# A change to a kernel

A Trainium2 kernel in raw Bass. Each change is traced through the code before it is run; then its result is given, and at the end why.

## The inputs

From the reference program:

~~~python
kernel_name = 'mk_gnn_resnorm_d2_gnn_r8_e57a64'
~~~

The reference program's inputs, by name, type and shape:

~~~text
x: float32 [12500, 64]
src: int32 [400000]
dst: int32 [400000]
L0_gnn_W1: float32 [128, 64]
L0_gnn_b1: float32 [64]
L0_gnn_W2: float32 [64, 64]
L0_gnn_b2: float32 [64]
L1_gnn_W: float32 [64, 256]
L1_gnn_att_src: float32 [1, 4, 64]
L1_gnn_att_dst: float32 [1, 4, 64]
L1_gnn_bias: float32 [64]
~~~

## The kernel

This version passes the check below. Parts that the changes do not touch are left out, as marked.

~~~python
import concourse.bass as bass
from concourse import mybir
from contextlib import ExitStack
N, E, D, H = 12500, 400000, 64, 4
P = 128
NB = -(-N // P)
LAST = N - (NB - 1) * P
TG = 8
GE = TG * P
GS = 8
TS = TG * GS
NT = E // P
NG = -(-E // GE)
NS = -(-NG // GS)
G = NS * GS
T = G * TG
EP = T * P
XW = D + 1 + H
UW = H * (D + 1)
YW = UW + H + 1
BIG = 2.0 ** 100
STEPS = G + NB - 1
AHEAD = 2 * GS - 1
PAST = AHEAD + 1
BF = 3 * D
PADNODE = 1000000
NC = -(-NT // P)
RL = NT - (NC - 1) * P
NU = -(-NC // 4)
NCH = 7
BC = NB // NCH
PAIRS = NB // 2
FOURS = -(-NB // 4)
XCUT = [0, 32, 64, NB]
QCUT = [0, 32, 64, 80, NB]
EPS = 1e-5
def build(nc, x, src, dst, W1, b1, W2, b2, W, att_src, att_dst, bias, out, q_dram, x_dram, srcT_dram,
          dstT_dram, dst_dram):
    f32, i32, bf16 = mybir.dt.float32, mybir.dt.int32, mybir.dt.bfloat16
    ALU, ACT, AX = mybir.AluOpType, mybir.ActivationFunctionType, mybir.AxisListType
    ds = bass.ds
    ctx = ExitStack()
    with ctx:
        def sb(name, shape, dt=f32):
            return ctx.enter_context(nc.sbuf_tensor(name, shape, dt))
        def sem(name):
            return ctx.enter_context(nc.semaphore(name))
        state = sb("state", [P, NB * UW])
        big = sb("big", [P, 2 * TS * XW + NB * XW])
        x1 = big[:, 2 * TS * XW:].rearrange("p (b d) -> p b d", d=XW)
        Mx = x1[:, :, D + 1:XW]
        S = sb("S", [P, 5 * TG, P], bf16)
        ST = sb("ST", [P, TG, P], bf16)
        Y = sb("Y", [P, TG, YW])
        rowD = sb("rowD", [32, GE], i32)
        rowX = sb("rowX", [P, GE + 1])
        rowR = rowX[0:32, :]
        rowA = sb("rowA", [P, GE])
        rowF = rowA[0:32, :]
        idx = sb("idx", [P, 2, TS], i32)
        dstc = sb("dstc", [P, 2, TS])
        edgeM = sb("edgeM", [P, 2 * TS, H])
        edgeE = sb("edgeE", [P, 2 * TS, H + 1])
# ... lines 64 to 93 left out
        wf = max_flat[:, 0:2 * D].rearrange("p (a d) -> p a d", a=2)
# ... lines 95 to 100 left out
        pu = ctx.enter_context(nc.psum_tensor("pu", [P, 2 * 512], f32))
        ps = [ctx.enter_context(nc.psum_tensor(f"ps{i}", [P, 512], f32)) for i in range(6)]
# ... lines 103 to 109 left out
        g0r = big[:, 0:TS * BF].bitcast(bf16).rearrange("p (t d) -> p t d", d=BF)
        g1 = big[:, 0:2 * TS * XW].rearrange("p (t d) -> p t d", d=XW)
        h1 = Yf[:, 0:TG * D].rearrange("p (t d) -> p t d", d=D)
        az1 = Yf[:, TG * D:2 * TG * D].rearrange("p (t d) -> p t d", d=D)
        az2 = Yf[:, 2 * TG * D:3 * TG * D]
        h2 = ps[1][:, :]
        h2p = rowX[:, 0:3 * TG * D // 2].bitcast(bf16).rearrange("p (k c) -> p k c", k=3)
        h1T = rowA[:, 0:4 * P].rearrange("p (t e) -> p t e", e=P)
        Sf = S[:, 3 * TG:5 * TG, :].rearrange("p t n -> p (t n)").bitcast(f32).rearrange("p (t n) -> p t n", n=P)
        rows_i = big[:, 0:NC * P].bitcast(i32)
        rows_f = big[:, NC * P:2 * NC * P]
        srcT = big[:, 2 * NC * P:2 * NC * P + T].bitcast(i32)
        dstT = big[:, 2 * NC * P + T:2 * NC * P + 2 * T]
        ln_t = [big[:, c * BC * D:(c + 1) * BC * D].rearrange("p (b d) -> p b d", d=D) for c in range(2)]
        spare = 2 * NC * P + 2 * T
        stT = [big[0:D + 1, spare + 4 * P * k:spare + 4 * P * (k + 1)] for k in range(2)]
        res = [big[:, spare + 4 * P * k:spare + 4 * P * (k + 1)] for k in range(2, 4)]
        xT = [rowA[:, 0:BC // 2 * P], rowX[:, 0:BC // 2 * P]]
        o2 = [Yf[:, k * 512:(k + 1) * 512] for k in range(4)]
        names = "idb b2 b2in load clr wf pad cst idn b_ld bt rows_in rf rt rc q_out t_out d_out".split()
        s = {n: sem("s_" + n) for n in names}
        idx_in = [sem("idx_in0"), sem("idx_in1")]
        dst_in = [sem("dst_in0"), sem("dst_in1")]
        gath = [sem(f"gath{p}") for p in range(2)]
        slot = [[sem(f"slot{p}{r}") for r in range(GS)] for p in range(2)]
        ready = sem("ready")
        row_in = sem("row_in")
        fredge_flatd = sem("fredge_flatd")
        gdone = sem("gdone")
        LAGS = [{"rel": 0, "S": 0, "stp": 0, "sts": 0, "z0": 0, "z1": 0, "az0": 0,
# ... lines 140 to 144 left out
        L = [{n: sem(f"l{l}_{n}") for n in LAGS[l]} for l in range(2)]
        class Turn:
            def __init__(self, eng, l, sn, r=0, b=0, tail=-1):
                self.eng, self.l, self.sn, self.r, self.b, self.tail = eng, l, sn, r, b, tail
                self.values = {}
            def has(self, lag):
                return lag > self.tail
            def after(self, stage, back):
                if back not in self.values:
                    value = self.sn + (PAST + 1 - back)
                    self.values[back] = value if isinstance(value, int) else self.eng.snap(value)
                self.eng.wait_ge(L[self.l][stage], self.values[back])
        class Past:
            def __init__(self, eng, name, n, top):
                self.eng, self.top = eng, top
                self.regs = [eng.alloc_register(f"{name}{j}") for j in range(n)]
                for x in self.regs:
                    eng.reg_mov(x, 0)
            def back(self, n):
                return self.eng.snap(self.regs[n - 1], min_val=0, max_val=self.top)
            def push(self, value):
                for a, b in zip(self.regs[::-1], self.regs[-2::-1]):
                    self.eng.reg_mov(a, b)
                self.eng.reg_mov(self.regs[0], value)
        def tails(eng, l, turn):
            for k in range(max(LAGS[l].values())):
                turn(Turn(eng, l, STEPS + k, tail=k))
        def prime(eng, l, names):
            for n in names.split():
                eng.sem_inc(L[l][n], PAST - LAGS[l][n])
        spl = sem("split")
        clean = sem("clean")
        dvs = sem("sg_chain")
        sgp, sgv = sem("sg_pe"), sem("sg_dve")
# ... lines 179 to 182 left out
        vch = sem("dve_chain")
# ... lines 184 to 190 left out
        def supers(eng, body):
            with eng.Fori(0, NS // 2) as q:
                body(q * 2, q, 0)
                body(q * 2 + 1, q, 1)
            if NS % 2:
                body(NS - 1, NS // 2, 0)
        def apart(eng):
            eng.sem_inc(idle, 1)
        class Walk:
            def __init__(self, eng, name):
                self.eng = eng
                self.first, self.last, self.ahead = [eng.alloc_register(f"{name}_{x}") for x in ("first", "last", "ahead")]
                eng.reg_mov(self.first, 0)
                eng.reg_mov(self.last, self.block(AHEAD + 1))
                eng.reg_mov(self.ahead, 0)
            def block(self, at):
                return self.eng.value_load(Bt[0:1, ds(at, 1)], min_val=0, max_val=NB - 1)
            def steps(self, l, i, turn, arrive=None):
                eng = self.eng
                apart(eng)
# ... lines 211 to 224 left out
        def _(sp):
# ... lines 226 to 229 left out
            for k in range(3):
                top = min(XCUT[k + 1], NB - 1)
                sp.dma_start(x0[:, XCUT[k]:top, :], xr[:, XCUT[k]:top, :]).then_inc(x_in[k], 16)
            sp.wait_ge(s["clr"], 1)
            sp.dma_start(x0[0:LAST, NB - 1, :], x[(NB - 1) * P:N, :]).then_inc(x_in[2], 16)
            for h in range(2):
                sp.dma_start(w2d[h * D:(h + 1) * D, h * D:(h + 1) * D], W2[:, :]).then_inc(s["load"], 16)
            sp.dma_start(b2r[:, 0, 0:D], b2.rearrange("(a d) -> a d", a=1)).then_inc(s["load"], 16)
            for h in range(2):
                sp.dma_start(wsb[h * D:(h + 1) * D, :], W[:, :]).then_inc(s["load"], 16)
            sp.dma_start(biasb[:, :], bias.rearrange("(a d) -> a d", a=1).to_broadcast([P, D])).then_inc(s["load"], 16)
            sp.dma_start(attb[:, 0, :], att_src.rearrange("a h d -> a (h d)").to_broadcast([P, H * D])
                         ).then_inc(s["load"], 16)
            sp.dma_start(attb[:, 1, :], att_dst.rearrange("a h d -> a (h d)").to_broadcast([P, H * D])
                         ).then_inc(s["load"], 16)
            sp.dma_start(dst_dram[0:E].rearrange("(a c) -> a c", a=16),
                         dst.rearrange("(a c) -> a c", a=16)).then_inc(s["d_out"], 16)
            sp.wait_ge(s["pad"], 1)
            sp.dma_start(dst_dram[E:EP].rearrange("(a c) -> a c", a=2),
                         rowD[0:2, 0:(EP - E) // 2]).then_inc(s["d_out"], 16)
            def q_chunk(k):
                sp.wait_ge(tab0["v"], -(-QCUT[k + 1] // 4))
                sp.dma_start(q_dram.rearrange("(b p) d -> p b d", p=P)[:, QCUT[k]:QCUT[k + 1], :],
                             pq[:, 1, QCUT[k]:QCUT[k + 1], :, :].rearrange("p b k d -> p b (k d)")
                             ).then_inc(s["q_out"], 16)
            q_chunk(0)
            q_chunk(1)
            sp.wait_ge(s["rc"], NU)
            sp.dma_start(srcT_dram[:, :], srcT).then_inc(s["t_out"], 16)
            q_chunk(2)
            sp.wait_ge(s["b2"], 1)
            sp.dma_start(b2q[:, :], b2p[0:1, :, :]).then_inc(s["b2in"], 16)
            sp.wait_ge(s["rc"], 2 * NU)
            sp.dma_start(dstT_dram[:, :], dstT).then_inc(s["t_out"], 16)
            q_chunk(3)
            sp.wait_ge(s["t_out"], 32)
            def chunk(l, i, half):
                sp.wait_ge(gdone, i + (l * NS + 1))
                sp.dma_start(idx[:, half, :], srcT_dram[:, ds(i * TS, TS)]).then_inc(idx_in[half], 16)
                sp.wait_ge(fredge_flatd, i + (l * NS + 1))
                sp.dma_start(dstc[:, half, :], dstT_dram[:, ds(i * TS, TS)]).then_inc(dst_in[half], 16)
            def landed(q, half):
                apart(sp)
                for r in range(GS):
                    sp.wait_ge(slot[half][r], q * (16 * TG) + 16 * TG)
                    sp.sem_inc(ready, 1)
                sp.sem_inc(gdone, 1)
            for i in range(2):
                chunk(0, i, i)
            with sp.Fori(0, (NS - 2) // 2) as q:
                for half in range(2):
                    landed(q, half)
                    chunk(0, q * 2 + (half + 2), half)
            for i in range((NS - 2) // 2 * 2, NS):
                landed(i // 2, i % 2)
                if i + 2 < NS:
                    chunk(0, i + 2, i % 2)
            for c in range(NCH):
                sp.wait_ge(x1_ok, c + 1)
                sp.wait_ge(tab1["v"], c + 1)
                sp.dma_start(x_dram.rearrange("(b p) d -> p b d", p=P)[:, c * BC:(c + 1) * BC, :],
                             x1[:, c * BC:(c + 1) * BC, :]).then_inc(x_out, 16)
            def chunk1(i, q, half):
                chunk(1, i, half)
                sp.wait_ge(sgv, i * 4 + 1)
                for h in range(H):
                    sp.dma_start(rowD[h * GS:(h + 1) * GS, :],
                                 dst_dram[ds(i * (GS * GE), GS * GE)].rearrange("(g e) -> g e", g=GS)
                                 ).then_inc(row_in, 16)
            sp.wait_ge(s["d_out"], 32)
            supers(sp, chunk1)
            sp.wait_ge(L[1]["y1"], STEPS + PAST)
            for h in range(H):
                sp.dma_start(wf[(h % 2) * D:(h % 2 + 1) * D, h // 2, :], W[:, h * D:(h + 1) * D]
                             ).then_inc(s["wf"], 16)
            for c in range(NCH):
                sp.wait_ge(normed, NCH + c + 1)
                top = min((c + 1) * BC, NB - 1)
                sp.dma_start(out[c * BC * P:top * P, :].rearrange("(b p) d -> p b d", p=P),
# ... lines 309 to 312 left out
        def _(pool):
            nc.gpsimd.iota(iotaf[:, :], [[1, P]], base=0, channel_multiplier=0,
                           allow_small_or_imprecise_dtypes=True).then_inc(s["cst"], 1)
            nc.gpsimd.iota(blk[:, :], [[P, NB]], base=0, channel_multiplier=0,
                           allow_small_or_imprecise_dtypes=True).then_inc(s["cst"], 1)
            nc.gpsimd.memset(ident[:, :], 0.0).then_inc(s["idn"], 1)
            pool.wait_ge(s["idn"], 1)
            nc.gpsimd.affine_select(out=ident[:, :], in_=ident[:, :], compare_op=ALU.not_equal, fill=1.0,
                                    base=0, pattern=[[-1, P]], channel_multiplier=1).then_inc(s["idn"], 1)
            for l in range(2):
                if l == 0:
                    pool.wait_ge(s["q_out"], 16 * (len(QCUT) - 1))
                    pool.wait_ge(s["bt"], 2)
                    pool.wait_ge(s["t_out"], 32)
                else:
                    pool.wait_ge(x_out, 16 * NCH)
                def gathers(i, q, half):
                    n = q + 1 + (0 if l == 0 else (NS - NS // 2 if half == 0 else NS // 2))
                    pool.wait_ge(idx_in[half], n * 16)
                    def steps_before(r):
                        gone = pool.value_load(Bt[0:1, ds(i * GS + r, 1)], min_val=0, max_val=NB - 1)
                        return pool.snap(i * GS + gone + (r + PAST - AHEAD))
                    free = steps_before(0)
                    for r in range(GS):
                        pool.wait_ge(L[l]["y1" if l else "z1"], free)
                        apart(pool)
                        for t in range(r * TG, r * TG + TG):
                            o = (g1 if l else g0r)[:, half * TS + t, :]
                            nc.gpsimd.indirect_dma_start(
                                o, None, x_dram if l else q_dram,
                                bass.IndirectOffsetOnAxis(ap=idx[:, half, t:t + 1], axis=0)
                            ).then_inc(gath[half] if l else slot[half][r], 16)
                            if t % TG == TG - 1 and r < GS - 1:
                                free = steps_before(r + 1)
                supers(pool, gathers)
        @block.vector
        def _(dve):
            v = nc.vector
            count = [0]
            def link(ins):
                count[0] += 1
                ins.then_inc(vch, 1)
                dve.wait_ge(vch, count[0])
            link(v.memset(x0[:, NB - 1, :], 0.0))
            link(v.memset(onesb[:, :], 1.0))
            link(v.memset(w2d[:, :], 0.0))
            v.memset(w1[D:D + 1, D:2 * D], 0.0).then_inc(s["clr"], 1)
            v.memset(rowD[:, :], PADNODE).then_inc(s["pad"], 1)
            for k in range(2):
                link(v.memset(stT[k][D:D + 1, :], 1.0))
            link(v.memset(va2[:, :], 0.0))
            link(v.memset(S[:, :, :], 0.0))
            dve.sem_inc(sgv, 1)
            link(v.memset(srcT[:, NT:T], 0))
            link(v.memset(dstT[:, NT:T], float(PADNODE)))
            dve.wait_ge(s["b_ld"], 16)
            v.memset(Bt[0:1, 0:AHEAD], 0).then_inc(s["bt"], 1)
            link(v.tensor_scalar(Bt[0:1, AHEAD:AHEAD + NG], Bt[0:1, AHEAD:AHEAD + NG], 7, None, ALU.arith_shift_right))
            v.memset(Bt[0:1, AHEAD + NG:AHEAD + G + 2], NB - 1).then_inc(s["bt"], 1)
            dve.wait_ge(s["cst"], 2)
            dve.wait_ge(s["idn"], 2)
            link(v.tensor_copy(iotas[0][:, :], iotaf[:, :]))
            v.tensor_copy(identb[:, :], ident[:, :]).then_inc(s["idb"], 1)
            dve.wait_ge(w1_in, 48)
            v.tensor_tensor(w1[0:D, 0:D], w1[0:D, 0:D], w1[0:D, D:2 * D], ALU.subtract).then_inc(w1_ok, 1)
            def rows(k):
                dve.wait_ge(s["rows_in"], 32 * (k + 1))
                if k:
                    dve.wait_ge(s["rt"], NU)
                link(v.tensor_copy(rows_f[:, 0:(NC - 1) * P], rows_i[:, 0:(NC - 1) * P]))
                v.tensor_copy(rows_f[0:RL, (NC - 1) * P:NC * P],
                              rows_i[0:RL, (NC - 1) * P:NC * P]).then_inc(s["rf"], 1)
            def weights():
                dve.wait_ge(s["load"], 8 * 16)
                for k in range(2):
                    link(v.tensor_tensor(attb[:, k, :], attb[:, k, :], wsb[:, :], ALU.mult))
# ... lines 389 to 396 left out
                link(v.tensor_copy(b2p[:, 1, :], b2r[:, 1, :]))
                v.tensor_tensor(b2p[:, 2, :], b2r[:, 1, :], b2p[:, 1, :], ALU.subtract).then_inc(s["b2"], 1)
            def four(ap, n):
                return ap[:, 0:n * P].rearrange("p (b x d) -> p x b d", x=2, d=D)
# ... lines 401 to 419 left out
            def hv(ap, h):
                return ap[:, h * 4:(h + 1) * 4, :]
            def places(k, half):
                k.after("S", 1)
                v.tensor_scalar(rel[:, :], dstc[:, half, ds(k.r * TG, TG)], blk[:, ds(k.b, 1)], None,
                                ALU.subtract).then_inc(L[k.l]["rel"], 1)
            def onehot(k, buf):
                k.after("rel", 0)
                v.tensor_tensor(S[:, ds(buf, TG), :], iotas[k.l][:, :].unsqueeze(1).to_broadcast([P, TG, P]),
                                rel[:, :].unsqueeze(2).to_broadcast([P, TG, P]),
                                ALU.is_equal).then_inc(L[k.l]["S"], 1)
            blocks = Past(dve, "block", 4, NB - 1)
            def turn0(half):
                m = L[0]
                def turn(k):
                    if k.has(4):
                        k.after("U", 4)
                        k.after("acc", 5)
                        v.tensor_reduce(usum[:, :], ps[6][:, 0:BF].rearrange("p (k d) -> p d k", k=3),
                                        AX.X, ALU.add).then_inc(m["us"], 1)
                    if k.has(3):
                        k.after("mid", 3)
                        v.tensor_tensor(h2p[:, 2, :], h2, h2p[:, 1, :], ALU.subtract).then_inc(m["lo"], 1)
                    if k.has(0):
                        places(k, half)
                        onehot(k, (k.sn % 4) * TG)
                        k.peek()
                    elif k.has(3):
                        k.after("lo", 3)
                    if k.has(4):
                        b = blocks.back(4 - max(k.tail, 0))
                        k.after("us", 4)
                        v.tensor_tensor(x0[:, ds(b, 1), :], x0[:, ds(b, 1), :], usum[:, :].unsqueeze(1),
                                        ALU.add).then_inc(m["acc"], 1)
                    if k.has(1):
                        for h in range(2):
                            k.after(f"az{h}", 1)
                            v.tensor_tensor(hv(h1, h), ps[4 + h][:, 0:256].rearrange("p (t d) -> p t d", d=D),
                                            hv(az1, h), ALU.max).then_inc(m[f"h{h}"], 1)
                    if k.has(2):
                        k.after("az2", 2)
                        k.after("lo", 3)
                        v.tensor_tensor(h2, ps[7][:, :], az2, ALU.max).then_inc(m["h2"], 1)
                        k.after("hi", 2)
                        v.tensor_tensor(h2, h2, h2p[:, 0, :], ALU.subtract).then_inc(m["rest"], 1)
                    if k.has(0):
                        blocks.push(k.b)
                return turn
            walk0 = Walk(dve, "walk0")
            def steps0(i, q, half):
                dve.wait_ge(dst_in[half], (q + 1) * 16)
                walk0.steps(0, i, turn0(half))
                dve.sem_inc(fredge_flatd, 1)
            prime(dve, 0, "rel S h0 h1 h2 rest lo us acc")
            dve.sem_inc(fredge_flatd, 2)
            dve.wait_ge(s["rc"], 2 * NU)
            for n in (1, 2, 4, 5, 6, 7):
                link(v.memset(ps[n][:, :], 0.0))
            link(v.memset(rowX[:, :], 0.0))
            dve.wait_ge(s["b2in"], 16)
            link(v.memset(Y[:, :, :], 0.0))
            dve.sem_inc(clean, 1)
            supers(dve, steps0)
            tails(dve, 0, turn0(0))
            dve.wait_ge(L[0]["acc"], STEPS + PAST)
            prime(dve, 1, "y1")
            link(v.memset(x1[:, :, D:D + 1], 1.0))
            def chunk_of(ap, c):
                return ap[:, c * BC:(c + 1) * BC]
            def centre(y, c, base):
                mm = mean[:, c * BC:(c + 1) * BC]
                link(v.tensor_reduce(mm, y, AX.X, ALU.add))
                link(v.tensor_scalar(mm, mm, 1.0 / D, None, ALU.mult))
                v.tensor_tensor(y, y, mm.unsqueeze(2).to_broadcast([P, BC, D]), ALU.subtract).then_inc(centred, 1)
            def spreads(c, base):
                vv = var[:, c * BC:(c + 1) * BC]
                dve.wait_ge(squared, base + c + 1)
                link(v.tensor_reduce(vv, ln_t[c % 2], AX.X, ALU.add))
                v.tensor_scalar(vv, vv, 1.0 / D, EPS, ALU.mult, ALU.add).then_inc(spread, 1)
            def scale(y, c, base):
                vv = var[:, c * BC:(c + 1) * BC]
                dve.wait_ge(rooted, base + c + 1)
                link(v.reciprocal(vv, vv))
                v.tensor_tensor(y, y, vv.unsqueeze(2).to_broadcast([P, BC, D]), ALU.mult).then_inc(normed, 1)
            def logits(c):
                dve.wait_ge(tab1["m"], c + 1)
                po = ps[6 + c % 2][:, 0:BC * 2 * H].rearrange("p (b e) -> p b e", e=2 * H)
                v.tensor_copy(adst[:, c * BC:(c + 1) * BC, :], po[:, :, H:2 * H])
                v.tensor_copy(x1[:, c * BC:(c + 1) * BC, D + 1:XW], po[:, :, 0:H]).then_inc(tab1["v"], 1)
# ... lines 509 to 535 left out
            link(v.memset(ps[2][:, :], 0.0))
            link(v.memset(ps[6][:, :], 0.0))
            link(v.memset(ps[7][:, :], 0.0))
            link(v.memset(Y[:, :, :], 0.0))
            link(v.memset(mnew[:, :], 0.0))
            link(v.memset(warm[:, :], 0.0))
            link(v.memset(wb[:, :, :], 0.0))
            link(v.memset(Tm[:, :, :], 0.0))
            link(v.memset(ee[:, :, :], 1.0))
            prime(dve, 1, "rel S adx zz lz dw y0 nz nl np mnew dd old acc")
            dve.sem_inc(clean, 1)
            def maxima(i, q, half):
                def lk(n, ins):
                    ins.then_inc(dvs, 1)
                    dve.wait_ge(dvs, i * 8 + n)
                dve.wait_ge(gath[half], q * (16 * TS) + 16 * TS)
                dve.sem_inc(gdone, 1)
                gt = g1[:, half * TS:(half + 1) * TS, D + 1:XW].rearrange("p (g j) h -> p j h g", j=TG)
                for h in range(H):
                    a = v.tensor_copy(edgeA[:, :, h * GS:(h + 1) * GS], gt[:, :, h, :])
                a.then_inc(sgv, 1)
                dve.wait_ge(row_in, i * (16 * H) + 16 * H)
                lk(1, v.tensor_tensor(rowR[:, 1:GE], rowD[:, 1:GE], rowD[:, 0:GE - 1], ALU.not_equal))
                lk(2, v.tensor_scalar(rowR[:, 1:GE], rowR[:, 1:GE], -BIG, None, ALU.mult))
                dve.wait_ge(sgp, i * 2 + 1)
                for h in range(2):
                    lk(3 + h, v.tensor_tensor_scan(rowF[:, h * 512:h * 512 + 512],
                                                   rowR[:, h * 512:h * 512 + 512], ps[3 + h][0:32, :],
                                                   -BIG if h == 0 else rowF[:, 511:512], ALU.add, ALU.max))
                rowM = rowD[:, :].bitcast(f32)
                v.tensor_tensor_scan(rowM[:, ::-1], rowR[:, 1:GE + 1][:, ::-1], rowF[:, ::-1],
                                     -BIG, ALU.add, ALU.max).then_inc(sgv, 1)
                dve.wait_ge(sgv, i * 4 + 3)
                v.tensor_scalar(rowF[0:GS, :], rowR[0:GS, 1:GE + 1], -1.0, None, ALU.is_lt).then_inc(sgv, 1)
                dve.wait_ge(sgp, i * 2 + 2)
                own = ds(half * TS, TS)
                pm = ps[3][:, 0:TG * 32].rearrange("p (j h g) -> p j h g", j=TG, h=H)
                for h in range(H):
                    a = v.tensor_copy(edgeM[:, own, h].rearrange("p (g j) -> p j g", j=TG), pm[:, :, h, :])
                lk(5, a)
                fl = ps[3][:, 256:256 + TG * GS].rearrange("p (j g) -> p j g", j=TG)
                lk(6, v.tensor_copy(edgeE[:, own, H].rearrange("p (g j) -> p j g", j=TG), fl))
                lk(7, v.tensor_tensor(edgeE[:, own, 0:H], edgeM[:, own, :],
                                      edgeE[:, own, H:H + 1].to_broadcast([P, TS, H]), ALU.mult))
                lk(8, v.tensor_scalar(edgeE[:, own, H].rearrange("p (g j) -> p j g", j=TG), fl, BIG, None,
                                      ALU.mult))
                dve.sem_inc(sgv, 1)
            tiles = Past(dve, "tile", 3, 2 * TS - TG)
            blocks1 = Past(dve, "blk", 5, NB - 1)
            def weigh(k, h, at):
                k.after(f"U{h}", 4)
                rows = slice(h * 4, h * 4 + 4)
                v.tensor_tensor(Y[:, rows, 0:UW].rearrange("p t (h d) -> p t h d", h=H),
                                g1[:, ds(at + h * 4, 4), 0:D + 1].unsqueeze(2).to_broadcast([P, 4, H, D + 1]),
                                wb[:, rows, :].unsqueeze(3).to_broadcast([P, 4, H, D + 1]),
                                ALU.mult).then_inc(L[1][f"y{h}"], 1)
            def turn1(half):
                m = L[1]
                def turn(k):
# ... lines 595 to 608 left out
                    if k.has(5):
                        k.after("old", 5)
                        k.after("tm", 5)
                        v.tensor_tensor(ab, ab, Tm[:, :, :], ALU.add).then_inc(m["acc"], 1)
                    if k.has(2):
                        here = tiles.back(2 - t)
                        zf = zz[:, :, :, :].rearrange("p a t h -> p (a t h)")
                        k.after("ad", 2)
                        v.tensor_reduce(adx[:, :, :],
                                        ps[2][:, 0:TG * 3 * H].rearrange("p (t k h) -> p t h k", k=3, h=H),
                                        AX.X, ALU.add).then_inc(m["adx"], 1)
                    if k.has(4):
                        b = blocks1.back(4 - t)
# ... lines 622 to 624 left out
                        v.tensor_tensor(nz[:, 0:1, :], ends[:, UW:UW + H].unsqueeze(1), adst[:, ds(b, 1), :],
                                        ALU.add).then_inc(m["nz"], 1)
                    if k.has(2):
                        k.after("adx", 2)
# ... lines 629 to 635 left out
                    if k.has(2):
                        k.after("zz", 2)
                        v.scalar_tensor_tensor(lz[:, :, :, :].rearrange("p a t h -> p (a t h)"), zf, 0.2, zf,
                                               ALU.mult, ALU.max).then_inc(m["lz"], 1)
                    if k.has(4):
                        k.after("nl", 4)
                        v.scalar_tensor_tensor(nz[:, 2, :], ends[:, UW + H:YW].to_broadcast([P, H]), -BIG,
                                               nz[:, 1, :], ALU.add, ALU.add).then_inc(m["np"], 1)
                    if k.has(2):
                        k.after("lz", 2)
# ... lines 646 to 663 left out
            def steps1(i, q, half):
                maxima(i, q, half)
                dve.wait_ge(dst_in[half], (q + 1 + (NS - NS // 2 if half == 0 else NS // 2)) * 16)
                walk1.steps(1, i, turn1(half))
                dve.sem_inc(fredge_flatd, 1)
# ... lines 669 to 674 left out
            def heads(j):
                if j >= 4:
                    dve.wait_ge(fin["tp"], j - 3)
                v.tensor_tensor(o2[j % 4].rearrange("p (b h d) -> p b h d", b=2, h=H), acc[:, j * 2:j * 2 + 2, :, 0:D],
                                Mx[:, j * 2:j * 2 + 2, :].unsqueeze(3).to_broadcast([P, 2, H, D]), ALU.mult
                                ).then_inc(fin["st"], 1)
            def residual(g):
                n = min(8, NB - g * 8)
                dve.wait_ge(fin["m"], g * 4 + n // 2)
                v.tensor_tensor(x1[:, g * 8:g * 8 + n, 0:D], x1[:, g * 8:g * 8 + n, 0:D],
                                ps[6 + g % 2][:, 0:n * D].rearrange("p (b d) -> p b d", d=D), ALU.add
                                ).then_inc(fin["v"], 1)
# ... lines 687 to 702 left out
        def _(pe):
            t_ = nc.tensor
            pe.wait_ge(s["idn"], 2)
            def index_rows(k, q):
                pe.wait_ge(s["rf"], k + 1)
                u = k * NU + q
                if u >= 2:
                    pe.wait_ge(s["rc"], u - 1)
                for c in range(q * 4, min(q * 4 + 4, NC)):
                    n = P if c < NC - 1 else RL
                    last = t_.transpose(ps[u % 2][:, c % 4 * P:c % 4 * P + n], rows_f[0:n, c * P:c * P + P],
                                        ident[0:n, 0:n])
                last.then_inc(s["rt"], 1)
            for k in range(FOURS + 1):
                if k < FOURS:
                    if k * 4 in XCUT:
                        pe.wait_ge(x_in[XCUT.index(k * 4)], 32 if XCUT.index(k * 4) == 2 else 16)
                    if k >= 2:
                        pe.wait_ge(tab0["tc"], k - 1)
# ... lines 722 to 740 left out
            def transposes(k, buf):
                k.after("S", 0)
                k.after("sts", 1)
                hot = S[:, ds(buf, TG), :]
                o = ps[0][:, :].bitcast(bf16)
                for t in range(TG):
                    last = t_.transpose(o[:, t * P:t * P + P], hot[:, t, :], identb[:, :])
                last.then_inc(L[k.l]["stp"], 1)
            def turn0(half):
                m = L[0]
                def turn(k):
                    if k.has(3):
                        buf = ((k.sn + 1) % 4) * TG
                        hot = S[:, ds(buf, TG), :]
                        k.after("lo", 3)
                        k.after("us", 4)
                        for t in range(TG):
                            last = t_.matmul(ps[6][:, 0:BF].rearrange("p (k d) -> p k d", k=3), hot[:, t, :],
                                             h2p[:, :, t * D:t * D + D], start=(t == 0), stop=(t == TG - 1))
                        last.then_inc(m["U"], 1)
                    if k.has(0):
                        transposes(k, (k.sn % 4) * TG)
                    if k.has(1):
                        k.after("hts", 2)
                        for h in range(2):
                            k.after(f"h{h}", 1)
                            for j in range(2):
                                last = t_.transpose(ps[2][:, (h * 2 + j) * P:(h * 2 + j) * P + P],
                                                    h1[:, h * 4 + 2 * j:h * 4 + 2 * j + 2, :]
                                                    .rearrange("p t d -> p (t d)"), ident[:, :])
                        last.then_inc(m["htp"], 1)
                    if k.has(0):
                        k.after("sts", 0)
                        for h in range(2):
                            for j in range(3):
                                t_.matmul(ps[4 + h][:, 0:256], identb[:, :],
                                          g0[:, ds(k.r * TG + (half * TS + 4 * h), 4), j, :], start=(j == 0),
                                          stop=False, skip_group_check=True)
                            for t in range(4):
                                for j in range(3):
                                    last = t_.matmul(ps[4 + h][:, t * D:t * D + D], ST[:, h * 4 + t, :],
                                                     pq[:, 0, ds(k.b, 1), j, :], start=False,
                                                     stop=(t == 3 and j == 2), skip_group_check=True)
                            last.then_inc(m[f"z{h}"], 1)
                        k.peek()
                    if k.has(1):
                        k.after("h2", 2)
                        t_.matmul(ps[7][:, :], onesb[:, :], b2q[:, :], start=True, stop=False,
                                  skip_group_check=True)
                        k.after("hts", 1)
                        for j in range(4):
                            last = t_.matmul(ps[7][:, j * P:j * P + P], h1T[:, j, :], w2d[:, :], start=False,
                                             stop=(j == 3), skip_group_check=True)
                        last.then_inc(m["z2"], 1)
                return turn
            walk0 = Walk(pe, "pe_walk0")
            def steps0(i, q, half):
                walk0.steps(0, i, turn0(half), lambda g: pe.wait_ge(ready, g + 1))
# ... lines 799 to 839 left out
            def sums(k, h):
                k.after(f"sf{h}", 3)
                k.after(f"y{h}", 3)
                bank = pu[:, ds(((k.sn + 1) % 2) * 512, YW)]
                for t in range(h * 4, h * 4 + 4):
                    last = t_.matmul(bank, Sf[:, t, :], Y[:, t, :], start=(t == 0), stop=(t == 7))
                last.then_inc(L[1][f"U{h}"], 1)
# ... lines 847 to 871 left out
            def steps1(i, q, half):
                turns(i)
                walk1.steps(1, i, turn)
# ... lines 875 to 898 left out
        def _(act):
# ... lines 900 to 903 left out
            def rows(k):
                a = (src, dst)[k]
                if k:
                    act.wait_ge(s["rf"], 1)
                act.dma_start(rows_i[:, 0:(NC - 1) * P].rearrange("p (c e) -> p c e", e=P),
                              a[0:(NC - 1) * P * P].rearrange("(c p e) -> p c e", p=P, e=P)
                              ).then_inc(s["rows_in"], 16)
                act.dma_start(rows_i[0:RL, (NC - 1) * P:NC * P],
                              a[(NC - 1) * P * P:E].rearrange("(p e) -> p e", e=P)).then_inc(s["rows_in"], 16)
            def index_rows(k, q):
                act.wait_ge(s["rt"], k * NU + q + 1)
                n = min(4 * P, NT - q * 4 * P)
                a_.copy((srcT, dstT)[k][:, q * 4 * P:q * 4 * P + n], ps[(k * NU + q) % 2][:, 0:n]
                        ).then_inc(s["rc"], 1)
            def four(ap, n):
                return ap[:, 0:n * P].rearrange("p (b x d) -> p x b d", x=2, d=D)
            for k in range(FOURS + 2):
# ... lines 921 to 942 left out
                if 18 <= k < 18 + NU:
                    index_rows(1, k - 18)
            act.wait_ge(s["bt"], 2)
            def to_sbuf(k):
                k.after("stp", 0)
                a_.copy(ST[:, :, :], ps[0][:, :].bitcast(bf16).rearrange("p (t n) -> p t n", t=TG)
                        ).then_inc(L[k.l]["sts"], 1)
            def turn0(k):
                m = L[0]
                if k.has(0):
                    to_sbuf(k)
                if k.has(2):
                    k.after("U", 3)
                    k.after("h2", 2)
                    a_.copy(h2p[:, 0, :], h2).then_inc(m["hi"], 1)
                if k.has(1):
                    k.after("htp", 1)
                    a_.copy(h1T[:, :, :], ps[2][:, :].rearrange("p (t n) -> p t n", t=4)).then_inc(m["hts"], 1)
                if k.has(2):
                    k.after("rest", 2)
                    a_.copy(h2p[:, 1, :], h2).then_inc(m["mid"], 1)
                if k.has(0):
                    for h in range(2):
                        k.after(f"z{h}", 0)
                        a_.mul(az1[:, h * 4:h * 4 + 4, :],
                               ps[4 + h][:, 0:256].rearrange("p (t d) -> p t d", d=D), 0.01
                               ).then_inc(m[f"az{h}"], 1)
                        k.peek()
                if k.has(1):
                    k.after("z2", 1)
                    a_.mul(az2, ps[7][:, :], 0.01).then_inc(m["az2"], 1)
            walk0 = Walk(act, "act_walk0")
            def steps0(i, q, half):
                walk0.steps(0, i, turn0)
# ... lines 977 to 980 left out
            def square(y, c, base):
                act.wait_ge(centred, base + c + 1)
                if c >= 2:
                    act.wait_ge(spread, base + c - 1)
                a_.activation(ln_t[c % 2], y, ACT.Square).then_inc(squared, 1)
            def root(c, base):
                vv = var[:, c * BC:(c + 1) * BC]
                act.wait_ge(spread, base + c + 1)
                a_.activation(vv, vv, ACT.Sqrt).then_inc(rooted, 1)
# ... lines 990 to 1004 left out
            def ends(k, h, back):
                k.after(f"U{h}", back + 1)
                at = act_tiles.back(back - max(k.tail, 0))
                a_.copy(Y[:, h * 4:h * 4 + 4, UW:YW], edgeE[:, ds(at + h * 4, 4), :])
                a_.copy(Sf[:, h * 4:h * 4 + 4, :], S[:, ds(((k.sn + (3 - back)) % 3) * TG + 4 * h, 4), :]
                        ).then_inc(L[1][f"sf{h}"], 1)
            def turn1(half):
                m = L[1]
                def turn(k):
# ... lines 1014 to 1025 left out
                    if k.has(4):
                        k.after("dd", 4)
                        a_.activation(ee[:, :, :], dd[:, :, :], ACT.Exp).then_inc(m["e"], 1)
                        b = act_blocks.back(4 - max(k.tail, 0))
                        a_.copy(Mx[:, ds(b, 1), :], mnew[:, :].unsqueeze(1)).then_inc(m["mb"], 1)
                        k.after("e", 4)
                        for h in range(H):
# ... lines 1033 to 1042 left out
            def steps1(i, q, half):
                a_.activation(warm[:, 1:2], warm[:, 0:1], ACT.Exp)
                walk1.steps(1, i, turn1(half))
            prime(act, 1, "sts w sf0 sf1 e mb tm")
            act.wait_ge(clean, 2)
            act.wait_ge(sgv, 5)
            supers(act, steps1)
            tails(act, 1, turn1(0))
# ... lines 1051 to 1063 left out
_IN = ["x", "src", "dst", "L0_gnn_W1", "L0_gnn_b1", "L0_gnn_W2", "L0_gnn_b2", "L1_gnn_W", "L1_gnn_att_src",
       "L1_gnn_att_dst", "L1_gnn_bias"]
def kernel(**inputs):
# ... lines 1067 to 1070 left out
    nc = _bacc.Bacc("TRN2", target_bir_lowering=False, num_devices=1)
    f32, i32 = _mybir.dt.float32, _mybir.dt.int32
    arrays, args = {}, []
    for name in _IN:
        a = _np.ascontiguousarray(inputs[name])
        arrays["in_" + name] = a
        args.append(nc.dram_tensor("in_" + name, a.shape, _mybir.dt.from_np(a.dtype), kind="ExternalInput").ap())
    args.append(nc.dram_tensor("out_0", (N, D), f32, kind="ExternalOutput").ap())
    for name, shape, dt in (("q_dram", (NB * P, BF), _mybir.dt.bfloat16), ("x_dram", (NB * P, XW), f32),
                            ("srcT_dram", (P, T), i32), ("dstT_dram", (P, T), f32), ("dst_dram", (EP,), i32)):
        args.append(nc.dram_tensor(name, shape, dt, kind="Internal").ap())
    build(nc, *args)
    r = _run(nc, [arrays], core_ids=[0])
    return r.results[0]["out_0"]
~~~

## The check

Each version is built for the chip and then run in the instruction-level simulator with its race detector on. The run must end, and the outputs must be finite and agree with the reference within bounds. A version can fail by a data race, a semaphore race, a deadlock, NaN or inf, wrong values, a read of memory that it has not written, or a refusal by the build. The simulator fills memory that was never written with NaN and refuses most reads of bytes that still belong to an earlier tile.

## Change 1, to the kernel above

~~~diff
--- before.py
+++ after.py
@@ -35,7 +35,7 @@
 QCUT = [0, 32, 64, 80, NB]
 EPS = 1e-5
 def build(nc, x, src, dst, W1, b1, W2, b2, W, att_src, att_dst, bias, out, q_dram, x_dram, srcT_dram,
-          dstT_dram, dst_dram):
+          dstT_dram, flag_dram):
     f32, i32, bf16 = mybir.dt.float32, mybir.dt.int32, mybir.dt.bfloat16
     ALU, ACT, AX = mybir.AluOpType, mybir.ActivationFunctionType, mybir.AxisListType
     ds = bass.ds
@@ -116,6 +116,8 @@
         h2p = rowX[:, 0:3 * TG * D // 2].bitcast(bf16).rearrange("p (k c) -> p k c", k=3)
         h1T = rowA[:, 0:4 * P].rearrange("p (t e) -> p t e", e=P)
         Sf = S[:, 3 * TG:5 * TG, :].rearrange("p t n -> p (t n)").bitcast(f32).rearrange("p (t n) -> p t n", n=P)
+        FLAGS = E // P
+        edges = big[:, 2 * TS * (BF // 2):2 * TS * (BF // 2) + FLAGS + 1]
         rows_i = big[:, 0:NC * P].bitcast(i32)
         rows_f = big[:, NC * P:2 * NC * P]
         srcT = big[:, 2 * NC * P:2 * NC * P + T].bitcast(i32)
@@ -126,7 +128,7 @@
         res = [big[:, spare + 4 * P * k:spare + 4 * P * (k + 1)] for k in range(2, 4)]
         xT = [rowA[:, 0:BC // 2 * P], rowX[:, 0:BC // 2 * P]]
         o2 = [Yf[:, k * 512:(k + 1) * 512] for k in range(4)]
-        names = "idb b2 b2in load clr wf pad cst idn b_ld bt rows_in rf rt rc q_out t_out d_out".split()
+        names = "idb b2 b2in load clr wf pad cst idn b_ld bt rows_in rf rt rc q_out t_out flag_in flag flag_out".split()
         s = {n: sem("s_" + n) for n in names}
         idx_in = [sem("idx_in0"), sem("idx_in1")]
         dst_in = [sem("dst_in0"), sem("dst_in1")]
@@ -242,11 +244,6 @@
                          ).then_inc(s["load"], 16)
             sp.dma_start(attb[:, 1, :], att_dst.rearrange("a h d -> a (h d)").to_broadcast([P, H * D])
                          ).then_inc(s["load"], 16)
-            sp.dma_start(dst_dram[0:E].rearrange("(a c) -> a c", a=16),
-                         dst.rearrange("(a c) -> a c", a=16)).then_inc(s["d_out"], 16)
-            sp.wait_ge(s["pad"], 1)
-            sp.dma_start(dst_dram[E:EP].rearrange("(a c) -> a c", a=2),
-                         rowD[0:2, 0:(EP - E) // 2]).then_inc(s["d_out"], 16)
             def q_chunk(k):
                 sp.wait_ge(tab0["v"], -(-QCUT[k + 1] // 4))
                 sp.dma_start(q_dram.rearrange("(b p) d -> p b d", p=P)[:, QCUT[k]:QCUT[k + 1], :],
@@ -263,6 +260,14 @@
             sp.dma_start(dstT_dram[:, :], dstT).then_inc(s["t_out"], 16)
             q_chunk(3)
             sp.wait_ge(s["t_out"], 32)
+            at = dst.rearrange("(p c) -> p c", p=P)
+            whole = edges.bitcast(i32)
+            sp.dma_start(whole[:, 1:FLAGS + 1], at).then_inc(s["flag_in"], 16)
+            sp.wait_ge(s["pad"], 1)
+            with nc.allow_non_contiguous_dma(reason="one destination per row"):
+                sp.dma_start(whole[1:P, 0:1], at[0:P - 1, FLAGS - 1:FLAGS]).then_inc(s["flag_in"], 16)
+            sp.dma_start(flag_dram[E:EP].rearrange("(a c) -> a c", a=2),
+                         rowD[0:2, 0:(EP - E) // 2].bitcast(f32)).then_inc(s["flag_out"], 16)
             def chunk(l, i, half):
                 sp.wait_ge(gdone, i + (l * NS + 1))
                 sp.dma_start(idx[:, half, :], srcT_dram[:, ds(i * TS, TS)]).then_inc(idx_in[half], 16)
@@ -276,6 +281,8 @@
                 sp.sem_inc(gdone, 1)
             for i in range(2):
                 chunk(0, i, i)
+            sp.wait_ge(s["flag"], 1)
+            sp.dma_start(flag_dram[0:E].rearrange("(p c) -> p c", p=P), edges[:, 0:FLAGS]).then_inc(s["flag_out"], 16)
             with sp.Fori(0, (NS - 2) // 2) as q:
                 for half in range(2):
                     landed(q, half)
@@ -293,10 +300,10 @@
                 chunk(1, i, half)
                 sp.wait_ge(sgv, i * 4 + 1)
                 for h in range(H):
-                    sp.dma_start(rowD[h * GS:(h + 1) * GS, :],
-                                 dst_dram[ds(i * (GS * GE), GS * GE)].rearrange("(g e) -> g e", g=GS)
+                    sp.dma_start(rowR[h * GS:(h + 1) * GS, 1:GE],
+                                 flag_dram[ds(i * (GS * GE), GS * GE)].rearrange("(g e) -> g e", g=GS)[:, 1:GE]
                                  ).then_inc(row_in, 16)
-            sp.wait_ge(s["d_out"], 32)
+            sp.wait_ge(s["flag_out"], 32)
             supers(sp, chunk1)
             sp.wait_ge(L[1]["y1"], STEPS + PAST)
             for h in range(H):
@@ -357,12 +364,11 @@
             link(v.memset(onesb[:, :], 1.0))
             link(v.memset(w2d[:, :], 0.0))
             v.memset(w1[D:D + 1, D:2 * D], 0.0).then_inc(s["clr"], 1)
-            v.memset(rowD[:, :], PADNODE).then_inc(s["pad"], 1)
+            v.memset(rowD[:, :].bitcast(f32), -BIG).then_inc(s["pad"], 1)
             for k in range(2):
                 link(v.memset(stT[k][D:D + 1, :], 1.0))
             link(v.memset(va2[:, :], 0.0))
             link(v.memset(S[:, :, :], 0.0))
-            dve.sem_inc(sgv, 1)
             link(v.memset(srcT[:, NT:T], 0))
             link(v.memset(dstT[:, NT:T], float(PADNODE)))
             dve.wait_ge(s["b_ld"], 16)
@@ -479,10 +485,16 @@
             dve.wait_ge(s["b2in"], 16)
             link(v.memset(Y[:, :, :], 0.0))
             dve.sem_inc(clean, 1)
+            whole = edges.bitcast(i32)
+            link(v.memset(whole[0:1, 0:1], -1))
+            dve.wait_ge(s["flag_in"], 32)
+            link(v.tensor_tensor(edges[:, 0:FLAGS], whole[:, 1:FLAGS + 1], whole[:, 0:FLAGS], ALU.not_equal))
+            v.tensor_scalar(edges[:, 0:FLAGS], edges[:, 0:FLAGS], -BIG, None, ALU.mult).then_inc(s["flag"], 1)
             supers(dve, steps0)
             tails(dve, 0, turn0(0))
             dve.wait_ge(L[0]["acc"], STEPS + PAST)
             prime(dve, 1, "y1")
+            dve.wait_ge(s["flag_out"], 32)
             link(v.memset(x1[:, :, D:D + 1], 1.0))
             def chunk_of(ap, c):
                 return ap[:, c * BC:(c + 1) * BC]
@@ -542,12 +554,13 @@
             link(v.memset(wb[:, :, :], 0.0))
             link(v.memset(Tm[:, :, :], 0.0))
             link(v.memset(ee[:, :, :], 1.0))
+            dve.sem_inc(sgv, 1)
             prime(dve, 1, "rel S adx zz lz dw y0 nz nl np mnew dd old acc")
             dve.sem_inc(clean, 1)
             def maxima(i, q, half):
                 def lk(n, ins):
                     ins.then_inc(dvs, 1)
-                    dve.wait_ge(dvs, i * 8 + n)
+                    dve.wait_ge(dvs, i * 7 + n)
                 dve.wait_ge(gath[half], q * (16 * TS) + 16 * TS)
                 dve.sem_inc(gdone, 1)
                 gt = g1[:, half * TS:(half + 1) * TS, D + 1:XW].rearrange("p (g j) h -> p j h g", j=TG)
@@ -555,29 +568,31 @@
                     a = v.tensor_copy(edgeA[:, :, h * GS:(h + 1) * GS], gt[:, :, h, :])
                 a.then_inc(sgv, 1)
                 dve.wait_ge(row_in, i * (16 * H) + 16 * H)
-                lk(1, v.tensor_tensor(rowR[:, 1:GE], rowD[:, 1:GE], rowD[:, 0:GE - 1], ALU.not_equal))
-                lk(2, v.tensor_scalar(rowR[:, 1:GE], rowR[:, 1:GE], -BIG, None, ALU.mult))
+                v.tensor_scalar(rowF[0:GS, :], rowR[0:GS, 1:GE + 1], -1.0, None, ALU.is_lt).then_inc(sgv, 1)
                 dve.wait_ge(sgp, i * 2 + 1)
+                pf = [ps[3][0:32, :], ps[4][0:32, :]]
                 for h in range(2):
-                    lk(3 + h, v.tensor_tensor_scan(rowF[:, h * 512:h * 512 + 512],
-                                                   rowR[:, h * 512:h * 512 + 512], ps[3 + h][0:32, :],
-                                                   -BIG if h == 0 else rowF[:, 511:512], ALU.add, ALU.max))
+                    lk(1 + h, v.tensor_tensor_scan(pf[h], rowR[:, h * 512:h * 512 + 512], pf[h],
+                                                   -BIG if h == 0 else pf[0][:, 511:512], ALU.add, ALU.max))
                 rowM = rowD[:, :].bitcast(f32)
-                v.tensor_tensor_scan(rowM[:, ::-1], rowR[:, 1:GE + 1][:, ::-1], rowF[:, ::-1],
-                                     -BIG, ALU.add, ALU.max).then_inc(sgv, 1)
-                dve.wait_ge(sgv, i * 4 + 3)
-                v.tensor_scalar(rowF[0:GS, :], rowR[0:GS, 1:GE + 1], -1.0, None, ALU.is_lt).then_inc(sgv, 1)
+                for h in (1, 0):
+                    a = v.tensor_tensor_scan(rowM[:, h * 512:h * 512 + 512][:, ::-1],
+                                             rowR[:, h * 512 + 1:h * 512 + 513][:, ::-1], pf[h][:, ::-1],
+                                             -BIG if h == 1 else rowM[:, 512:513], ALU.add, ALU.max)
+                    if h:
+                        lk(3, a)
+                a.then_inc(sgv, 1)
                 dve.wait_ge(sgp, i * 2 + 2)
                 own = ds(half * TS, TS)
                 pm = ps[3][:, 0:TG * 32].rearrange("p (j h g) -> p j h g", j=TG, h=H)
                 for h in range(H):
                     a = v.tensor_copy(edgeM[:, own, h].rearrange("p (g j) -> p j g", j=TG), pm[:, :, h, :])
-                lk(5, a)
+                lk(4, a)
                 fl = ps[3][:, 256:256 + TG * GS].rearrange("p (j g) -> p j g", j=TG)
-                lk(6, v.tensor_copy(edgeE[:, own, H].rearrange("p (g j) -> p j g", j=TG), fl))
-                lk(7, v.tensor_tensor(edgeE[:, own, 0:H], edgeM[:, own, :],
+                lk(5, v.tensor_copy(edgeE[:, own, H].rearrange("p (g j) -> p j g", j=TG), fl))
+                lk(6, v.tensor_tensor(edgeE[:, own, 0:H], edgeM[:, own, :],
                                       edgeE[:, own, H:H + 1].to_broadcast([P, TS, H]), ALU.mult))
-                lk(8, v.tensor_scalar(edgeE[:, own, H].rearrange("p (g j) -> p j g", j=TG), fl, BIG, None,
+                lk(7, v.tensor_scalar(edgeE[:, own, H].rearrange("p (g j) -> p j g", j=TG), fl, BIG, None,
                                       ALU.mult))
                 dve.sem_inc(sgv, 1)
             tiles = Past(dve, "tile", 3, 2 * TS - TG)
@@ -1077,7 +1092,7 @@
         args.append(nc.dram_tensor("in_" + name, a.shape, _mybir.dt.from_np(a.dtype), kind="ExternalInput").ap())
     args.append(nc.dram_tensor("out_0", (N, D), f32, kind="ExternalOutput").ap())
     for name, shape, dt in (("q_dram", (NB * P, BF), _mybir.dt.bfloat16), ("x_dram", (NB * P, XW), f32),
-                            ("srcT_dram", (P, T), i32), ("dstT_dram", (P, T), f32), ("dst_dram", (EP,), i32)):
+                            ("srcT_dram", (P, T), i32), ("dstT_dram", (P, T), f32), ("flag_dram", (EP,), f32)):
         args.append(nc.dram_tensor(name, shape, dt, kind="Internal").ap())
     build(nc, *args)
     r = _run(nc, [arrays], core_ids=[0])
~~~

### Trace

1. The hunks, in order.
 - The signature and dram list: `dst_dram` (i32) becomes `flag_dram` (f32, EP).
 - A new view `edges` of `big`.
 - Semaphores: `d_out` goes, and `flag_in`, `flag`, `flag_out` come.
 - SP: the two `dst_dram` copies go. After `t_out`, new loads go into `whole` and a pad store is made from `rowD`; after the first two chunks there is a store of `edges`. `chunk1` loads `rowR` instead of `rowD`.
 - DVE prelude: `rowD` is filled with -BIG, and the early `sgv` increment goes.
 - DVE before layer 0: memset of `whole[0:1, 0:1]`, wait `flag_in`, compare, multiply, `flag`.
 - DVE after layer 0: wait `flag_out`; the `sgv` increment now sits before `prime`.
 - `maxima`: `dvs` counts by 7, scans run in ps[3] and ps[4] in place, and the order of the flag write and the backward scan is swapped.

2. Constants: NB=98, TS=64, XW=69, BF=192, E=400000, NS=49, T=3136, NC=25, EP=401408, FLAGS=3125. `big` has 8832+6762=15594 columns. `edges` starts at 2*64*96=12288 and ends at 12288+3126=15414, so it is in bounds. `g0r` is `big[:, 0:12288]`, which ends where `edges` begins.

3. What else uses columns 12288 to 15414? `dstT` is `big[:, 2*NC*P + T:2*NC*P + 2*T]`, from 6400+3136=9536 to 12672. It overlaps the first 384 columns of `edges`. `stT` and `res` cover 12672 to 14720, and `x1` covers 8832 to 15594. Each needs an order against the new writers.

4. SP's loads into `whole`. They follow `sp.wait_ge(s["t_out"], 32)`, so the store of `dstT` has completed. They also follow `q_chunk(3)`, which waits `tab0["v"]` for 25 groups. The readers of `stT` and `res` are in left-out lines; the last group of the table is counted by then, and nothing printed contradicts it. The SP side is ordered against `dstT`.

5. DVE's own write into `whole`: `link(v.memset(whole[0:1, 0:1], -1))`. This touches partition 0, column 12288 of `big`, which is `dstT[0, 2752]`, a real destination since 2752 < 3125. The reader of that word is `sp.dma_start(dstT_dram[:, :], dstT).then_inc(s["t_out"], 16)`. Is the memset ordered after that read?
 The DVE waits in front of it are `dve.wait_ge(s["rc"], 2 * NU)`, which SP also waits for before issuing the store, and `dve.wait_ge(s["b2in"], 16)`. The second comes from the `b2q` load, which SP issues before `sp.wait_ge(s["rc"], 2 * NU)` and hence before the store. The rest are DVE's own `vch` links over ps banks, `rowX` and `Y`.
 `t_out` is not waited for by DVE here. `dve.wait_ge(s["flag_in"], 32)` would carry the order, since SP passes `t_out` first, but it stands after the memset. So DMA read and DVE write of column 12288 are concurrent.

6. Could an unprinted line order them? The DVE lines from the `rc` wait to the memset are all printed, and the store is issued only after `rc` reached 2*NU. After DVE's `rc` wait stand only the `b2in` wait and DVE's own `vch` links, and neither orders the store's completion. The Trainium skill's DMA page says the completion semaphore is the order available to an author; issuing a DMA earlier or having spare time does not count. The memsets in between take a few microseconds, so the value may often survive, but if SP is held in `q_chunk(2)` or the `b2` wait, `dstT_dram` could receive an int -1 pattern, which reads as NaN in f32. It is a race by order in every case.

7. Compare in place. `edges[:, 0:3125]` is written from `whole[:, 1:3126]` and `whole[:, 0:3125]`. Element j reads words j and j+1 and writes word j; element j+1 reads j+1 and j+2. An ascending stream is right, and the skill's VectorE page says tensor_tensor has no two-port mode that would split the pattern. The linked wait precedes the exact in-place multiply. `whole[p, 0]` for p of 1 to 127 comes from `at[0:P - 1, FLAGS - 1:FLAGS]`, the previous row's last edge. The values are right.

8. Semaphores. `flag_in` gets 16+16 and is waited at 32; `flag_out` gets 16+16 and is waited at 32 by SP and DVE. SP waits `flag` after chunks 0 and 1, whose printed `fredge_flatd` supply of 2 precedes the flags on DVE; the initial `gdone` increments are left out. DVE's `flag_in` wait needs SP past `pad`, which DVE gives early. No cycle shows. The printed `d_out` users are all gone.

9. Layer 0 beside `edges`: gathers fill only columns below 12288, and the first write of `x1`, `link(v.memset(x1[:, :, D:D + 1], 1.0))`, follows `flag_out` at 32. Ordered.

10. `rowR` aliases `rowX`, which layer 0 uses through `h2p`. SP's first load waits `sgv` at 1, and that increment now follows layer 0 and the memsets on DVE. For i=1 it waits 5: 1 from the start, plus edgeA, flags, scan and final. The next load thus follows the last reader. Columns 0 and 1024 are not loaded; their setting is in left-out lines that the change does not touch.

11. `dvs`: links 1, 2 for the forward scans, 3 for the upper backward scan, 4 to 7 after; seven per trip, so i*7+n holds. The lower backward scan is followed by `sgp` at i*2+2. PE's waits on `sgv` are in left-out `turns`; a wait at i*4+4 covers both swapped writes, and a lower one cannot be judged.

12. Scans in PSUM: f32 output, one PSUM tensor input with `rowR` in SBUF, and a PSUM pointer scalar, which the PSUM page does not count as a tensor input. The lower backward scan starts from `rowM[:, 512:513]`, written by link 3. Legal and ordered. Pad flags of -BIG make each pad edge its own segment, but its one-hot row stays empty because `dstT` holds PADNODE.

13. Weighing: the scan rewrite, counts and reuse of `rowR` close on printed lines, but for PE's waits on `sgv` and the setting of `rowR`'s columns 0 and 1024. The memset of `whole[0:1, 0:1]` against the store of `dstT` does not close, and no schedule orders the two. The race detector should meet it before layer 0. Forecast: a data race on `big` column 12288.

Verdict before the run: it fails with a data race (chance of passing: 7 in 100).

### Result

The version failed with a data race.

~~~text
RaceCondition: Single-core race (core 0)
WRITE(big) without proper synchronization with prior op READ(big) that updates s_t_out to 32, but this WRITE only waited on s_t_out >= 0. The prior op is SDMA packets on HWDGE queue of SP (qSPDynamicHW) engines 0,1,2,3,4,5,6,7,8,9,10,11,12,13,14,15 (#18 on engine 0).
Prior Instruction I-79 :  SP DMACopy wait:S[s_rc]>=14 out=[dt.float32@dstT_dram_set:[[3136, 128], [1, 3136]]] in=[dt.float32@big_set+9536:[[15594, 128], [1, 3136]]] queue=qSPDynamicHW mode=Copy oob_is_err=True cce_op=AluOpType.bypass single_packet=False ant_dge_precooked=True  update:S[s_t_out]+=16
Current Instruction I-2657 : DVE Memset out=[dt.int32@big_set+12288:[[15594, 1], [1, 1]]] mode=Const constant=4294967295  update:S[dve_chain]++1
~~~

## Trying a fix

Step 5 found it. The prior READ is I-79, the `dstT` store from `big` column 9536 that raises `s_t_out` to 32; the current WRITE is I-2657, the DVE memset at column 12288. The repair must place that memset behind the store's completion; moving it below the `flag_in` wait does.

~~~diff
--- before.py
+++ after.py
@@ -487,6 +487,6 @@
             dve.sem_inc(clean, 1)
             whole = edges.bitcast(i32)
+            dve.wait_ge(s["flag_in"], 32)
             link(v.memset(whole[0:1, 0:1], -1))
-            dve.wait_ge(s["flag_in"], 32)
             link(v.tensor_tensor(edges[:, 0:FLAGS], whole[:, 1:FLAGS + 1], whole[:, 0:FLAGS], ALU.not_equal))
             v.tensor_scalar(edges[:, 0:FLAGS], edges[:, 0:FLAGS], -BIG, None, ALU.mult).then_inc(s["flag"], 1)
~~~

SP issues both `flag_in` loads after its wait for `t_out` at 32, so `flag_in` at 32 puts the memset after the store's read. The loads never touch partition 0, column 12288, and `link` still precedes the compare. No count or wait is added. The remaining risk is a hidden fault: the left-out PE waits on `sgv` against the swapped writes, the left-out setting of `rowR`'s edge columns, or the in-place PSUM scans. Chance of passing: 82 in 100.

The patched version passed the check.

The run confirms the cause: the race is gone and no second fault shows in the simulator; the patched version was not run on a chip. The move cures the fault, because `flag_in` at 32 lies behind SP's `t_out` wait. The memset also waits for both loads now, as the compare did already. The forecast's risks named from left-out lines were guesses, and none showed.

## Why change 1 failed

The rule comes from the message and from the DMA page of the Trainium skill: the full completion increment is the order an author has.

Before the change, DVE's next write over `dstT`'s columns was the one to `x1`, after layer 0. DVE's `dst_in` waits stood ahead of it, and SP issues those loads only after `t_out` at 32.

On a chip the hazard is real: a late store would put the bits of -1, NaN in f32, in that place. How often it would happen is not run.

The trace in hindsight. The forecast was right, and by the right cause. Step 5 decided it, and step 6 found no other order on the printed lines. One remark in step 6 is false: SP held in `q_chunk(2)` or in the `b2` wait could not let the memset get ahead of the store, because both stand before the `b2q` load, and DVE waits for that load's `b2in` before the memset. Only a delay after that load, in SP's issue of the store or in the store's own DMA, could do so. The missing order itself stands. Step 11 leaves PE's waits on `sgv` open because `turns` is left out, and step 10 leans on left-out lines for columns 0 and 1024 of `rowR`; step 4 does the same for the readers of `stT` and `res`. The patched version, which differs by one moved line, settles these for the simulator's check only. The duration "a few microseconds" in step 6 is an estimate, not run.

To carry over. When a new view is laid over a buffer that a DMA still reads, check every first write through it, a one-word memset included, for an order after that DMA's read ahead of the write, such as a wait on its completion semaphore or on something issued only after a wait on it; a wait one line later does not cover it.
